# A change to a kernel

A Trainium2 kernel in raw Bass. Each change is traced through the code before it is run; then its result is given, and at the end why.

## The inputs

From the reference program:

~~~python
kernel_name = 'mk_gnn_ffn_d2_gnn_r8_8d4dd6'
~~~

The reference program's inputs, by name, type and shape:

~~~text
x: float32 [6250, 256]
src: int32 [206250]
dst: int32 [206250]
edge_attr_3: float32 [206250, 3]
L0_gnn_W: float32 [256, 256]
L0_gnn_a_src: float32 [8, 32]
L0_gnn_a_dst: float32 [8, 32]
L0_gnn_edge_W: float32 [256, 3]
L0_gnn_edge_b: float32 [256]
L0_gnn_bias: float32 [256]
L0_ffn_Wr: float32 [256, 8]
L0_ffn_br: float32 [8]
L0_ffn_ln_g: float32 [8, 256]
L0_ffn_ln_b: float32 [8, 256]
L0_ffn_W1: float32 [8, 256, 1024]
L0_ffn_b1: float32 [8, 1024]
L0_ffn_W2: float32 [8, 1024, 256]
L0_ffn_b2: float32 [8, 256]
L1_gnn_W: float32 [256, 256]
L1_gnn_attn_l: float32 [1, 8, 32]
L1_gnn_attn_r: float32 [1, 8, 32]
L1_gnn_bias: float32 [256]
L1_ffn_gate_w: float32 [256, 8]
L1_ffn_gate_b: float32 [8]
L1_ffn_w1: float32 [8, 256, 1024]
L1_ffn_b1: float32 [8, 1024]
L1_ffn_w2: float32 [8, 1024, 256]
L1_ffn_b2: float32 [8, 256]
~~~

## The kernel

This version passes the check below. Parts that the changes do not touch are left out, as marked.

~~~python
from contextlib import ExitStack
import numpy as np
import concourse.bass as bass
from concourse import mybir
F32 = mybir.dt.float32
BF16 = mybir.dt.bfloat16
I32 = mybir.dt.int32
I16 = mybir.dt.int16
ALU = mybir.AluOpType
ACT = mybir.ActivationFunctionType
AX_X = mybir.AxisListType.X
P = 128
N, D, E = 6250, 256, 206250
HEADS, DH = 8, 32
NT = -(-N // P)
NP = NT * P
ROW = D + HEADS
PROJ = D + 2 * HEADS
G = 512
CH = G // P
NG = -(-E // G)
GT = -(-NG // P)
E_FULL = (NG - 1) * G
E_LAST = E - E_FULL
W = GT * P
WIN = 32
K3 = 3 * WIN
SB = 13
COLS = SB * HEADS
BEHIND = 31
MAXSLOT = NG + (N - 1) // WIN
ST = 5
TL = ST * P
MAXSTEP = -(-(MAXSLOT - 3 * SB) // (2 * SB))
RING = 5
REC = 3 * G + 1
PARTS = 12
LINKS = 2 * SB + 2
PAD_DST = 100000
PAD16 = 30000
MASKED = -1.0e30
EPS = 1e-5
assert MAXSLOT <= (2 * MAXSTEP + 3) * SB and (2 * MAXSTEP + 4) * SB <= TL and PARTS * 8 == K3
def semaphores(nc, ctx, prefix):
    taken = []
    def retire():
        nc.clear_and_free_semaphores(taken)
        nc.all_engine_barrier()
    def sem(name):
        taken.append(nc.alloc_semaphore(prefix + name))
        return taken[-1]
    ctx.callback(retire)
    return sem
def hold(eng, sem, value, passed):
    eng.wait_ge(sem, value)
    eng.sem_inc(passed, 1)
def plan_phase(nc, io, dr):
    with ExitStack() as ctx:
        sb = lambda n, s, d: ctx.enter_context(nc.sbuf_tensor("pl_" + n, s, d))
        ps = lambda n, s: ctx.enter_context(nc.psum_tensor("pl_" + n, s, F32))
        sem = semaphores(nc, ctx, "pl_")
        FULL = GT - 1
        LEFT = NG - FULL * P
# ... lines 64 to 66 left out
        part = sb("part", [P, GT, PARTS, G], BF16)
# ... lines 68 to 93 left out
        s_in, s_end, s_attr, s_pad, s_const, s_z, s_dsp = (sem(n) for n in ("in", "end", "attr", "pad", "const", "z", "dsp"))
# ... lines 95 to 97 left out
        N_STORES = 8 + 2 + 2 + GT + GT + 2 * ST + 6
# ... lines 99 to 186 left out
        def _(pe):
            pe.wait_ge(s_const, 3)
            pe.wait_ge(s_row, 1)
            for n in range(5):
                mm = nc.tensor.matmul(ps_b[:, n, :], one[0:1, :], grow[0:1, n, :], start=True, stop=True)
            mm.then_inc(s_bc, 1)
        @block.vector
        def _(v):
            steps = [0]
            def done(ins):
                steps[0] += 1
                ins.then_inc(s_chain, 1)
                v.wait_ge(s_chain, steps[0])
            def tt(o, a, b, op):
                done(nc.vector.tensor_tensor(o, a, b, op))
            def ts(o, a, s1, s2, *ops):
                done(nc.vector.tensor_scalar(o, a, s1, s2, *ops))
            def whole(o, i, m, a):
                ts(o, i, m, a, ALU.mult, ALU.add)
                ts(o, o, 12582912.0, None, ALU.add)
                ts(o, o, -12582912.0, None, ALU.add)
# ... lines 208 to 213 left out
            FIRST, LAST, CUM, EXCL, LIN, LNK = 1, 5, 0, 2, 3, 4
# ... lines 215 to 253 left out
            def leftovers(t):
                v.wait_ge(s_hi, t + 1)
                seen = attr[:, t, :, :].rearrange("p e c -> p c e")
                nc.vector.tensor_tensor(seen, seen, part[:, t, 0:3, :], ALU.subtract).then_inc(s_res, 1)
            v.wait_ge(s_in, 32)
            nc.vector.tensor_scalar(d16[:, :, :], dst_i[:, :, :], float(PAD16), None, ALU.min).then_inc(s_d16, 1)
# ... lines 260 to 272 left out
def node_phase(nc, io, dr, layer):
    first = layer == 0
    with ExitStack() as ctx:
        sb = lambda n, s, d: ctx.enter_context(nc.sbuf_tensor(f"n{layer}_" + n, s, d))
        ps = lambda n, s: ctx.enter_context(nc.psum_tensor(f"n{layer}_" + n, s, F32))
        sem = semaphores(nc, ctx, f"n{layer}_")
        U = 7
# ... lines 280 to 292 left out
        ident = sb("ident", [P, P], F32)
# ... lines 294 to 304 left out
        ps_w = ps("ps_w", [P, 2, 512])
        s_x = [sem(f"x{c}") for c in range(U)]
        s_w, s_const, s_zero, s_stat, s_var, s_std, s_chain = (sem(n) for n in ("w", "const", "zero", "stat", "var", "std", "chain"))
        s_wt, s_wtr, s_wa, s_wrdy, s_amat, s_xg, s_xt, s_xts, s_h, s_row, s_p0, s_r1, s_p1, s_p2, s_a2, s_a2s = (
            sem(n) for n in ("wt", "wtr", "wa", "wrdy", "amat", "xg", "xt", "xts", "h", "row", "p0", "r1", "p1", "p2", "a2", "a2s"))
# ... lines 310 to 314 left out
        def _(sp):
# ... lines 316 to 329 left out
            for t in range(NT):
                k = t % U
                sp.wait_ge(s_row, t + 1)
                sp.dma_start(dr["table"][t * P:(t + 1) * P, :], row[:, k, 0:ROW]).then_inc(s_st[k], 16)
                if first:
                    sp.wait_ge(s_p2, t + 1)
# ... lines 336 to 344 left out
        def _(pool):
            nc.gpsimd.memset(ident[:, :], 0.0).then_inc(s_const, 1)
            nc.gpsimd.memset(amask[:, :, :], 1.0).then_inc(s_const, 1)
            pool.wait_ge(s_const, 2)
            nc.gpsimd.affine_select(out=ident[:, :], in_=ident[:, :], compare_op=ALU.not_equal, fill=1.0, base=0,
                                    pattern=[[-1, P]], channel_multiplier=1).then_inc(s_const, 1)
            nc.gpsimd.affine_select(out=amask[:, :, :], in_=amask[:, :, :], compare_op=ALU.is_ge, fill=0.0, base=0,
                                    pattern=[[P, 2], [-DH, HEADS]], channel_multiplier=1).then_inc(s_const, 1)
            pool.wait_ge(s_const, 4)
            nc.gpsimd.affine_select(out=amask[:, :, :], in_=amask[:, :, :], compare_op=ALU.is_ge, fill=0.0, base=DH - 1,
                                    pattern=[[-P, 2], [DH, HEADS]], channel_multiplier=-1).then_inc(s_const, 1)
            if first:
                for t in range(NT):
# ... lines 358 to 361 left out
        def _(pe):
            pe.wait_ge(s_const, 5)
            pe.wait_ge(s_w, 48)
            for o in range(2):
                for i in range(2):
                    mm = nc.tensor.transpose(ps_x[:, i, o * P:(o + 1) * P], w_in[:, o, i * P:(i + 1) * P], ident[:, :])
            mm.then_inc(s_wt, 1)
            pe.wait_ge(s_wtr, 1)
            pe.wait_ge(s_amat, 1)
            by_out = w_in if first else w_tr
            for i in range(2):
                for o in range(2):
                    mm = nc.tensor.matmul(ps_w[:, i, 0:2 * HEADS], by_out[:, o, i * P:(i + 1) * P], amat[:, o, :], start=(o == 0), stop=(o == 1))
            mm.then_inc(s_wa, 1)
            def turn(t):
                pe.wait_ge(s_xg, t + 1)
                if t >= 2:
                    pe.wait_ge(s_xts, t - 1)
                for c in range(2):
                    mm = nc.tensor.transpose(ps_x[:, t % 2, c * P:(c + 1) * P], xg[:, t % U, c * P:(c + 1) * P], ident[:, :])
                mm.then_inc(s_xt, 1)
            def project(t):
                pe.wait_ge(s_xts, t + 1)
                if t >= 2:
                    pe.wait_ge(s_row, t - 1)
                for c in range(2):
                    mm = nc.tensor.matmul(ps_h[:, t % 2, 0:PROJ], xt[:, t % U, c, :], w[:, c, :], start=(c == 0), stop=(c == 1))
                mm.then_inc(s_h, 1)
            turn(0)
            turn(1)
# ... lines 392 to 397 left out
        def _(act):
            act.wait_ge(s_wt, 1)
            if first:
                nc.scalar.copy(w[:, :, 0:D], ps_x[:, 0:2, 0:D]).then_inc(s_wtr, 1)
            else:
                nc.scalar.copy(w_tr[:, :, :], ps_x[:, 0:2, 0:D]).then_inc(s_wtr, 1)
                nc.scalar.copy(w[:, :, 0:D], w_in[:, :, :]).then_inc(s_wtr, 1)
            act.wait_ge(s_wa, 1)
            nc.scalar.copy(w[:, :, D:PROJ], ps_w[:, :, 0:2 * HEADS]).then_inc(s_wtr, 1)
            act.wait_ge(s_wtr, 2 if first else 3)
            act.sem_inc(s_wrdy, 1)
            act.wait_ge(s_var, 1)
            nc.scalar.activation(std[:, :], var[:, :], ACT.Sqrt, bias=eps[:, 0:1]).then_inc(s_std, 1)
            def copy_x(t):
                act.wait_ge(s_xt, t + 1)
                nc.scalar.copy(xt[:, t % U, :, :], ps_x[:, t % 2, 0:D].rearrange("p (c n) -> p c n", c=2)).then_inc(s_xts, 1)
            def copy_h(t):
                k = t % U
                act.wait_ge(s_h, t + 1)
                if t >= U:
                    act.wait_ge(s_st[k], n_st * (t // U))
                    act.wait_ge(s_r1 if first else s_a2, t - U + 1)
                if first:
                    nc.scalar.copy(hp[:, k, 0, :], ps_h[:, t % 2, 0:D]).then_inc(s_p0, 1)
                nc.scalar.copy(row[:, k, :], ps_h[:, t % 2, 0:PROJ]).then_inc(s_row, 1)
            copy_x(0)
            copy_x(1)
# ... lines 425 to 429 left out
        def _(v):
            steps = [0]
            def done(ins):
                steps[0] += 1
                ins.then_inc(s_chain, 1)
                v.wait_ge(s_chain, steps[0])
# ... lines 436 to 458 left out
            def normalise(t):
                if t >= U:
                    v.wait_ge(s_xt, t - U + 1)
                nc.vector.tensor_scalar(xg[:, t % U, :], xs[:, t, :], mean[:, t:t + 1], rstd[:, t:t + 1],
                                        ALU.subtract, ALU.mult).then_inc(s_xg, 1)
            def parts(t):
                k = t % U
                v.wait_ge(s_row, t + 1)
                v.wait_ge(s_p0, t + 1)
                if t >= U:
                    v.wait_ge(s_p2, t - U + 1)
                nc.vector.tensor_tensor(hr[:, k, :], row[:, k, 0:D], hp[:, k, 0, :], ALU.subtract).then_inc(s_r1, 1)
                v.wait_ge(s_r1, t + 1)
                nc.vector.tensor_copy(hp[:, k, 1, :], hr[:, k, :]).then_inc(s_p1, 1)
            def logits(t):
                v.wait_ge(s_row, t + 1)
                nc.vector.tensor_copy(a2f[:, t, :], row[:, t % U, ROW:PROJ]).then_inc(s_a2, 1)
            for t in range(3):
                normalise(t)
# ... lines 478 to 492 left out
def edge_phase(nc, io, dr, layer):
    first = layer == 0
    with ExitStack() as ctx:
        sb = lambda n, s, d: ctx.enter_context(nc.sbuf_tensor(f"e{layer}_" + n, s, d))
        ps = lambda n, s: ctx.enter_context(nc.psum_tensor(f"e{layer}_" + n, s, F32))
        sem = semaphores(nc, ctx, f"e{layer}_")
        OHW = SB * CH * WIN
        SELW = SB * WIN
        WIDE = 2 * COLS - HEADS
        KEEP = 6
        PAD_M = P - WIN
        ident = sb("ident", [P, P], F32)
# ... lines 505 to 515 left out
        oh = sb("oh", [P, 2, OHW + PAD_M], F32)
        sel = sb("sel", [P, 2, SELW + PAD_M], F32)
        at = sb("at", [K3, RING, 2, G], I16)
        ohT = sb("ohT", [K3, 2, G], BF16)
        rows = sb("rows", [P, 2, SB, CH, ROW], F32)
# ... lines 521 to 526 left out
        wT = sb("wT", [COLS, G], F32)
# ... lines 528 to 535 left out
        res = sb("res", [P, KEEP + 1, ROW], F32)
        cs = sb("cs", [P, ROW], F32)
        if first:
            hp = sb("hp", [K3, RING, D], BF16)
            w_st = sb("w_st", [4, D], F32)
            w_rest = sb("w_rest", [4, D], F32)
            w_part = sb("w_part", [4, 3, D], BF16)
            w_enc = sb("w_enc", [K3, D], BF16)
            adst = sb("adst", [P, 2], F32)
            hmask = sb("hmask", [P, 2, HEADS], F32)
            hwide = sb("hwide", [P, 2, WIDE], F32)
            encr = sb("encr", [P, 2, G], F32)
            u = sb("u", [P, 2, 2, G], F32)
            lk, fmax, near = sb("lk", [COLS, G], F32), sb("fmax", [COLS, G], F32), mx
            nodes, lags = miota, pm
            ps_enc = ps("ps_enc", [P, 512])
            ps_hd = ps("ps_hd", [P, 2, 512])
        else:
            aw = sb("aw", [K3, RING, WIDE], BF16)
            ps_k, ps_f, ps_i = ps("ps_k", [P, 512]), ps("ps_f", [P, 512]), ps("ps_i", [P, 512])
            lk, fmax, near = ps_k[0:COLS, :], ps_f[0:COLS, :], ps_f[0:COLS, :]
            nodes, lags = ps_i[:, 0:WIN], ps_i[:, WIN:2 * WIN]
        ps_X = ps("ps_X", [P, 512])
        ps_o = ps("ps_o", [P, 512])
        ps_w = ps("ps_w", [P, 2, CH, P])
        ps_s = ps("ps_s", [P, 512])
        s_nb, s_const, s_w, s_wp, s_we, s_init, s_ready = (sem(n) for n in ("nb", "const", "w", "wp", "we", "init", "ready"))
        s_ld = [sem(f"ld{r}") for r in range(RING)]
        s_ei, s_ns, s_fr, s_rows = ([sem(f"{n}{k}") for k in range(2)] for n in ("ei", "ns", "fr", "rows"))
        s_nid, s_dn, s_oht, s_enc, s_hd, s_relu, s_u, s_xa = (sem(n) for n in ("nid", "dn", "oht", "enc", "hd", "relu", "u", "xa"))
        s_X, s_y, s_lk, s_f, s_b, s_turn, s_q, s_f8, s_mr, s_mc, s_al, s_d, s_col, s_phi, s_phb, s_cf, s_m = (
            sem(n) for n in ("X", "y", "lk", "f", "b", "turn", "q", "f8", "mr", "mc", "al", "d", "col", "phi", "phb", "cf", "m"))
        s_z, s_exp, s_wt, s_wc, s_sc, s_cs, s_o, s_ev, s_out = (sem(n) for n in ("z", "exp", "wt", "wc", "sc", "cs", "o", "ev", "out"))
        s_pv, s_pp, s_pa, s_ps, s_pg = (sem(n) for n in ("pv", "pp", "pa", "ps", "pg"))
        N_LD = 32
        N_ROWS = 16 * SB * CH
        EV0, O0, OUT0 = 10, SB, 16
        CF, PH = 2 * COLS, 2 * COLS + 2
        PER = 2 if first else 1
        row_of = lambda tile: tile[0:1, :].rearrange("a (h x) -> a h x", h=HEADS)
        def ring(s):
            return s % 4 if s < 12 else 4
        def loads_of(b, s):
            return b * (3 * N_LD) + (s // 4 + 1) * N_LD if s < 12 else b * N_LD + N_LD
        def kept(s):
            return s % KEEP if s < 2 * KEEP else KEEP
        def since(s):
            return SB - KEEP if s < KEEP else KEEP if s < 2 * KEEP else SB
        def behind(s):
            return 5 if s < 4 else 4 if s < 12 else SB
        def steps_of(eng):
            eng.wait_ge(s_nb, 32)
            return eng.value_load(nbi[0:1, 0:1], min_val=1, max_val=MAXSTEP)
        block = ctx.enter_context(nc.Block())
        @block.sync
        def _(sp):
            sp.dma_start(nbi[0:1, :], dr["nblk"][:, :]).then_inc(s_nb, 16)
            sp.dma_start(tab[0:1, :], dr["blk"].rearrange("(a r) c -> a (r c)", a=1)).then_inc(s_nb, 16)
            if first:
                with nc.allow_non_contiguous_dma(reason="a 256 x 3 matrix and attention columns transposed, once"):
# ... lines 596 to 598 left out
            def entry(t):
                why = "the planning stage writes only groups and starts of windows that lie inside their arrays"
                _, vals = nc.values_load_multi_w_load_instructions(tab[0:1, bass.ds(t * 3, 3)], engines=[sp.engine], min_val=0, max_val=NP,
                                                                   skip_runtime_bounds_check_because=why)
                return [nc.s_assert_within(x, 0, NG - 1 if c == 0 else NP, skip_runtime_bounds_check_because=why) for c, x in enumerate(vals)]
            def tables(t, k):
                with nc.allow_non_contiguous_dma(reason="an edge's numbers go to the partition that its row goes to"):
                    sp.dma_start(eidx[:, k, :, :], dr["eslot"][bass.ds(t, SB), :, :].rearrange("t p c -> p t c")).then_inc(s_ei[k], 16)
                sp.dma_start(ns[:, k, :], dr["nsf"][bass.ds(t, SB + 1)].partition_broadcast(P)).then_inc(s_ns[k], 16)
            def flags(t, k):
                sp.dma_start(fr[:, k, :], dr["rec"][bass.ds(t, SB), :].unsqueeze(1).to_broadcast([SB, HEADS, REC])).then_inc(s_fr[k], 16)
                sp.dma_start(link[0:1, k, 0:HEADS * LINKS].rearrange("a (h x) -> a h x", h=HEADS)[:, :, 1:LINKS - 1],
                             dr["flg"][bass.ds(t, SB), :].rearrange("(a t) c -> a (t c)", a=1).unsqueeze(1).to_broadcast([1, HEADS, 2 * SB])
                             ).then_inc(s_fr[k], 16)
            def load(r, g, n):
                if first:
                    sp.dma_start(at[:, r, :, :].rearrange("q c e -> q (c e)"),
                                 dr["grp"][bass.ds(g, 1), :, :, :].rearrange("a m c e -> a m (c e)").to_broadcast([K3 // PARTS, PARTS, 2 * G])
                                 ).then_inc(s_ld[r], 16)
                    sp.dma_start(hp[:, r, :], dr["hp"][bass.ds(n, WIN), :, :].rearrange("n p d -> (n p) d")).then_inc(s_ld[r], 16)
                else:
                    sp.dma_start(at[:, r, 1, :], dr["grp"][bass.ds(g, 1), 0, 1, :].to_broadcast([K3, G])).then_inc(s_ld[r], 16)
                    with nc.allow_non_contiguous_dma(reason="eight logits of a node's three parts"):
                        sp.dma_start(aw[:, r, COLS - HEADS:COLS], dr["a2p"][bass.ds(n, WIN), :, :].rearrange("n p d -> (n p) d")).then_inc(s_ld[r], 16)
            def store(t, s, n):
                hold(sp, s_out, t * 16 - (32 * SB - OUT0), s_ps)
                hold(sp, s_ev, t - (BEHIND - 1 - EV0), s_ps)
                sp.dma_start(dr["agg"][bass.ds(n, WIN), :], res[0:WIN, kept((s - BEHIND) % SB), :]).then_inc(s_out, 16)
            sp.wait_ge(s_ready, 1)
            for b in range(2):
# ... lines 629 to 648 left out
            def phase(b, k):
                for s in range(SB):
                    t = b * SB + (2 * SB + s)
                    hold(sp, s_hd if first else s_xa, t * PER - (behind(s) - 1) * PER, s_ps)
                    g, n, back = entry(t)
                    load(ring(s), g, n)
                    store(t, s, back)
                    if s == 2:
                        hold(sp, s_z, b + 1, s_ps)
                        flags(t - 2, k)
                    if s == 6:
                        hold(sp, s_lk, b + 2, s_ps)
                        hold(sp, s_dn, b * 2 + 4, s_ps)
                        tables(t + (SB - 6), 1 - k)
# ... lines 663 to 674 left out
        def _(pool):
            nc.gpsimd.memset(ident[:, :], 0.0).then_inc(s_const, 1)
            nc.gpsimd.memset(one[:, :], 1.0).then_inc(s_const, 1)
            pool.wait_ge(s_const, 2)
# ... lines 679 to 686 left out
            if first:
                nc.gpsimd.memset(hmask[:, :, :], 1.0).then_inc(s_const, 1)
                pool.wait_ge(s_const, 7)
                nc.gpsimd.affine_select(out=hmask[:, :, :], in_=hmask[:, :, :], compare_op=ALU.is_ge, fill=0.0, base=0,
                                        pattern=[[P, 2], [-DH, HEADS]], channel_multiplier=1).then_inc(s_const, 1)
                pool.wait_ge(s_const, 8)
                nc.gpsimd.affine_select(out=hmask[:, :, :], in_=hmask[:, :, :], compare_op=ALU.is_ge, fill=0.0, base=DH - 1,
                                        pattern=[[-P, 2], [DH, HEADS]], channel_multiplier=-1).then_inc(s_const, 1)
            def gather(k, s):
                for j in range(CH):
                    pool.indirect_dma_start(rows[:, k, s, j, :], None, dr["table"][:, :],
                                            bass.IndirectOffsetOnAxis(eidx[:, k, s, j:j + 1], 0)).then_inc(s_rows[k], 16)
            for k in range(2):
                pool.wait_ge(s_ei[k], 16)
                for s in range(SB):
                    gather(k, s)
            steps = steps_of(pool)
            def phase(b, k, turn):
                hold(pool, s_ei[k], turn * 16 + 16, s_pg)
                for s in range(SB):
                    hold(pool, s_o, b * SB + (O0 + s + 1), s_pg)
                    gather(k, s)
            phase(0, 0, 1)
            with pool.Fori(0, steps) as i:
                phase(i * 2 + 1, 1, i + 1)
                phase(i * 2 + 2, 0, i + 2)
        @block.tensor
        def _(pe):
            pe.wait_ge(s_const, 9 if first else 6)
            pe.wait_ge(s_ready, 1)
            if first:
                pe.wait_ge(s_we, 16 * 9)
            pe.sem_inc(s_o, O0)
            def enc(b, s, h):
                t = b * SB + s
                free = not isinstance(t, int) or t > 0
# ... lines 723 to 732 left out
            def free_scores(b):
                if not (isinstance(b, int) and b == 0):
                    hold(pe, s_lk, b, s_pp)
            def score(b, s, h, last):
                if last:
                    hold(pe, s_u, (b * SB + s) * 2 + (h + 1), s_pp)
                nc.tensor.matmul(ps_X[0:COLS, :], hwide[:, h, COLS - HEADS * (s + 1):2 * COLS - HEADS * (s + 1)], u[:, par(s), h, :],
                                 start=(s == 0 and h == 0), stop=False, skip_group_check=True).then_inc(s_xa, 1)
            def score_owner(b, s):
                hold(pe, s_oht, b * SB + (s + 1), s_pp)
                nc.tensor.matmul(ps_X[0:COLS, :], aw[:, ring(s), COLS - HEADS * (s + 1):2 * COLS - HEADS * (s + 1)], ohT[:, par(s), :],
                                 start=(s == 0), stop=False, skip_group_check=True).then_inc(s_xa, 1)
            def products(b):
                for s in range(SB):
# ... lines 747 to 762 left out
            def logits(b):
                hold(pe, s_al, b + 1, s_pp)
                for j in range(CH):
                    mm = nc.tensor.matmul(ps_X[0:COLS, j * P:(j + 1) * P], alog[:, j, :], ident[:, :],
                                          start=False, stop=True, skip_group_check=True)
                mm.then_inc(s_X, 1)
            def turned(b):
                hold(pe, s_b, b + 1, s_pp)
                nc.tensor.transpose(ps_s[0:1, 0:COLS], bmax[:, 0:1], ident[0:COLS, 0:COLS])
                nc.tensor.transpose(ps_s[0:1, COLS:2 * COLS], bmax[:, G - 1:G], ident[0:COLS, 0:COLS]).then_inc(s_turn, 1)
            def columns(b):
                hold(pe, s_mc, b + 1, s_pp)
                for n in range(2):
                    nc.tensor.matmul(ps_s[0:COLS, CF + n:CF + n + 1], mcol[0:1, n, :], one[0:1, 0:1], start=True, stop=True)
                hold(pe, s_phi, b + 1, s_pp)
                nc.tensor.matmul(ps_s[:, PH:PH + HEADS], one[0:1, :], phi[0:1, :], start=True, stop=True).then_inc(s_col, 1)
            def weights(b, k):
                hold(pe, s_exp, b + 1, s_pp)
                for j in range(CH):
                    mm = nc.tensor.transpose(ps_w[:, k, j, 0:COLS], wT[:, j * P:(j + 1) * P], ident[0:COLS, 0:COLS])
                mm.then_inc(s_wt, 1)
            def total(b, k, s):
                t = b * SB + s
                hold(pe, s_sc, t + 1, s_pp)
                hold(pe, s_ev, t + EV0, s_pp)
                for j in range(CH):
                    at_j = (s * CH + j) * WIN
                    nc.tensor.matmul(ps_o[:, 0:ROW], oh[:, k, at_j:at_j + P], rows[:, k, s, j, :], start=(j == 0), stop=False)
                if s == 0:
                    hold(pe, s_cs, b * 2 + 2, s_pp)
                seen = cs[:, :] if s == 0 else res[:, kept(s - 1), :]
                nc.tensor.matmul(ps_o[:, 0:ROW], sel[:, k, s * WIN:s * WIN + P], seen, start=False, stop=True).then_inc(s_o, 1)
            def phase(b, k, pre, turn):
                m, n = b + 1, b + 2
                for s in range(SB):
                    total(b, k, s)
                    if pre and s == 2:
                        free_scores(n)
                    if first and pre:
                        for h in range(2):
                            enc(n, s, h)
                            if s >= 2:
                                score(n, s - 2, h, False)
                    if turn and s == 1:
                        logits(m)
                    if not first and pre and s >= 2:
                        score_owner(n, s - 2)
                    if turn and s == 4:
                        turned(m)
                    if turn and s == 7:
                        columns(m)
                    if turn and s == 10:
                        weights(m, 1 - k)
                if pre:
                    for s in range(SB - 2, SB):
                        if first:
                            score(n, s, 0, True)
                            score(n, s, 1, True)
                        else:
                            score_owner(n, s)
# ... lines 823 to 840 left out
        def _(act):
            act.wait_ge(s_ready, 1)
            act.sem_inc(s_ev, EV0)
            def relu(b, s):
                t = b * SB + s
                for h in range(2):
                    hold(act, s_enc, t * 2 + (h + 1), s_pa)
                    nc.scalar.activation(encr[:, h, :], ps_enc[:, :], ACT.Relu).then_inc(s_relu, 1)
            def sources(b, k, turn):
                hold(act, s_rows[k], turn * N_ROWS + N_ROWS, s_pa)
                nc.scalar.copy(alog[:, :, :].rearrange("p j (s h) -> p s j h", h=HEADS), rows[:, k, :, :, D:ROW]).then_inc(s_al, 1)
            def leak(b):
                hold(act, s_X, b + 1, s_pa)
                nc.scalar.activation(y[:, :], ps_X[0:COLS, :], ACT.Copy, scale=0.2).then_inc(s_y, 1)
            def fade(b):
                hold(act, s_d, b + 1, s_pa)
                nc.scalar.activation(phi[0:1, :], dphi[0:1, :], ACT.Exp).then_inc(s_phi, 1)
            def power(b):
                hold(act, s_z, b + 1, s_pa)
                nc.scalar.activation(wT[:, :], z[:, :], ACT.Exp).then_inc(s_exp, 1)
            def place(b, k):
                hold(act, s_wt, b + 1, s_pa)
                nc.scalar.copy(rows[:, k, :, :, D:ROW], ps_w[:, k, :, 0:COLS].rearrange("p j (s h) -> p s j h", h=HEADS)).then_inc(s_wc, 1)
            def evict(b, s):
                t = b * SB + s
                hold(act, s_o, t + (1 + O0), s_pa)
                if not isinstance(t, int) or t + BEHIND - 2 * SB + 1 >= since(s):
                    hold(act, s_out, t * 16 + 16 * (BEHIND - 2 * SB + 2 - since(s)), s_pa)
                nc.scalar.copy(res[0:WIN, kept(s), :], ps_o[0:WIN, 0:ROW]).then_inc(s_ev, 1)
            def phase(b, k, pre, turn, turns):
                m, n = b + 1, b + 2
                for s in range(SB):
                    evict(b, s)
                    if first and pre:
                        relu(n, s)
                    if turn and s == 1:
                        sources(m, 1 - k, turns)
                        leak(m)
                    if turn and s == 6:
                        fade(m)
                    if turn and s == 9:
                        power(m)
                    if turn and s == 10:
                        place(m, 1 - k)
            if first:
                for s in range(SB):
                    relu(0, s)
            sources(0, 0, 0)
# ... lines 889 to 903 left out
        def _(v):
            steps = [0]
            def done(ins):
                steps[0] += 1
                ins.then_inc(s_init, 1)
                v.wait_ge(s_init, steps[0])
# ... lines 910 to 937 left out
            def node_ids(b, k, turn):
                hold(v, s_ns[k], turn * 16 + 16, s_pv)
                nc.vector.tensor_scalar(nid[:, k, :], ns[0:K3, k, 1:SB + 1], q3[0:K3, 0:1], None, ALU.add).then_inc(s_nid, 1)
                hold(v, s_nid, b + 1, s_pv)
            def owners(b, k, s, p):
                t = b * SB + s
                hold(v, s_ld[ring(s)], loads_of(b, s), s_pv)
                if not isinstance(t, int) or t >= 2:
                    hold(v, s_hd if first else s_xa, t * PER - PER, s_pv)
                nc.vector.tensor_scalar(ohT[:, p, :], at[:, ring(s), 1, :], nid[:, k, s:s + 1], None, ALU.is_equal).then_inc(s_oht, 1)
            def products(b, s, p):
                t = b * SB + s
                for h in range(2):
                    hold(v, s_relu, t * 2 + (h + 1), s_pv)
                    hold(v, s_hd, t * 2 + (h + 1), s_pv)
                    if not isinstance(t, int) or t >= 2:
                        hold(v, s_xa, t * 2 + (h - 3), s_pv)
                    nc.vector.scalar_tensor_tensor(u[:, p, h, :], encr[:, h, :], adst[:, h:h + 1], ps_hd[:, h, :],
                                                   ALU.add, ALU.mult).then_inc(s_u, 1)
            def distances(b, k, turn):
                hold(v, s_ei[k], turn * 16 + 16, s_pv)
                hold(v, s_ns[k], turn * 16 + 16, s_pv)
                nc.vector.tensor_tensor(dn[:, :, :], eidx[:, k, :, CH:2 * CH], ns[:, k, 1:SB + 1].unsqueeze(2).to_broadcast([P, SB, CH]),
                                        ALU.subtract).then_inc(s_dn, 1)
                nc.vector.tensor_tensor(dd[:, :], ns[:, k, 1:SB + 1], ns[:, k, 0:SB], ALU.subtract).then_inc(s_dn, 1)
            def one_hots(b, k):
                hold(v, s_dn, b * 2 + 2, s_pv)
                nc.vector.tensor_tensor(oh[:, k, 0:OHW].rearrange("p (x m) -> p x m", m=WIN),
                                        dn[:, :, :].rearrange("p s j -> p (s j)").unsqueeze(2).to_broadcast([P, SB * CH, WIN]),
                                        nodes[:, :].unsqueeze(1).to_broadcast([P, SB * CH, WIN]), ALU.is_equal)
                nc.vector.tensor_tensor(sel[:, k, 0:SELW].rearrange("p (x m) -> p x m", m=WIN),
                                        dd[:, :].unsqueeze(2).to_broadcast([P, SB, WIN]),
                                        lags[:, :].unsqueeze(1).to_broadcast([P, SB, WIN]), ALU.is_equal)
            def largest(b):
                hold(v, s_y, b + 1, s_pv)
                nc.vector.tensor_tensor(lk[:, :], ps_X[0:COLS, :], y[:, :], ALU.max).then_inc(s_lk, 1)
            def runs_forth(b, k, turn):
                hold(v, s_fr[k], turn * 32 + 32, s_pv)
                hold(v, s_lk, b + 1, s_pv)
                nc.vector.tensor_tensor_scan(fmax[:, :], fr[:, k, 0:G], lk[:, :], 0.0, ALU.add, ALU.max).then_inc(s_f, 1)
            def runs_back(b, k):
                hold(v, s_f, b + 1, s_pv)
                nc.vector.tensor_tensor_scan(bmax[:, ::-1], fr[:, k, G:0:-1], fmax[:, ::-1], 0.0, ALU.add, ALU.max).then_inc(s_b, 1)
            def chain(b, k):
                nc.vector.tensor_copy(row_of(qrow)[:, :, 0], row_of(mrow)[:, :, LINKS - 2]).then_inc(s_q, 1)
                hold(v, s_turn, b + 1, s_pv)
                nc.vector.tensor_copy(row_of(qrow)[:, :, 1:LINKS - 1].rearrange("a h (s n) -> a n s h", n=2),
                                      ps_s[0:1, 0:2 * COLS].rearrange("a (n s h) -> a n s h", n=2, h=HEADS)).then_inc(s_q, 1)
                hold(v, s_q, b * 2 + 2, s_pv)
                nc.vector.tensor_tensor_scan(frow[0:1, :], link[0:1, k, 0:HEADS * LINKS], qrow[0:1, :], 0.0, ALU.add, ALU.max).then_inc(s_f8, 1)
# ... lines 988 to 994 left out
            def peaks(b, k):
                hold(v, s_col, b + 1, s_pv)
                nc.vector.tensor_copy(cf[:, :], ps_s[0:COLS, CF:CF + 2]).then_inc(s_cf, 1)
                hold(v, s_cf, b + 1, s_pv)
                nc.vector.scalar_tensor_tensor(near[:, :], fr[:, k, G + 1:2 * G + 1], cf[:, 0:1], bmax[:, :], ALU.add, ALU.max).then_inc(s_m, 1)
                hold(v, s_m, b * 2 + 1, s_pv)
                nc.vector.scalar_tensor_tensor(mx[:, :], fr[:, k, 2 * G + 1:REC], cf[:, 1:2], near[:, :], ALU.add, ALU.max).then_inc(s_m, 1)
                hold(v, s_m, b * 2 + 2, s_pv)
                nc.vector.tensor_tensor(z[:, :], lk[:, :], mx[:, :], ALU.subtract).then_inc(s_z, 1)
            def carried(b):
                hold(v, s_ev, b * SB + EV0, s_pv)
                last = kept(SB - 1)
                nc.vector.tensor_tensor(cs[0:WIN, 0:D].rearrange("p (h c) -> p h c", h=HEADS), res[0:WIN, last, 0:D].rearrange("p (h c) -> p h c", h=HEADS),
                                        ps_s[0:WIN, PH:PH + HEADS].unsqueeze(2).to_broadcast([WIN, HEADS, DH]), ALU.mult).then_inc(s_cs, 1)
                nc.vector.tensor_tensor(cs[0:WIN, D:ROW], res[0:WIN, last, D:ROW], ps_s[0:WIN, PH:PH + HEADS], ALU.mult).then_inc(s_cs, 1)
            def scaled(b, k, s):
                if s == 0:
                    hold(v, s_wc, b + 1, s_pv)
                part = rows[:, k, s, :, 0:D].rearrange("p j (h c) -> p j h c", h=HEADS)
                nc.vector.tensor_tensor(part, part, ps_w[:, k, :, s * HEADS:(s + 1) * HEADS].unsqueeze(3).to_broadcast([P, CH, HEADS, DH]), ALU.mult).then_inc(s_sc, 1)
            ahead = 1 if first else 0
            def phase(b, k, pre, turn, turns, next_turns):
                m, n = b + 1, b + 2
                if pre:
                    node_ids(n, k, next_turns)
                if first and pre:
                    owners(n, k, 0, par(0))
                carried(b)
                for s in range(SB):
                    if s + 2 < SB:
                        scaled(b, k, s + 2)
                    elif turn:
                        scaled(m, 1 - k, s + 2 - SB)
                    if pre and s + ahead < SB:
                        owners(n, k, s + ahead, par(s + ahead))
                    if first and pre:
                        products(n, s, par(s))
                    if turn and s == 0:
                        distances(m, 1 - k, turns)
                    if turn and s == 1:
                        largest(m)
                    if turn and s == 2:
                        runs_forth(m, 1 - k, turns)
                    if turn and s == 3:
                        runs_back(m, 1 - k)
                    if turn and s == 5:
                        chain(m, 1 - k)
                    if turn and s == 8:
                        peaks(m, 1 - k)
                    if turn and s == 9:
                        one_hots(m, 1 - k)
# ... lines 1046 to 1078 left out
TB = 256
SUB = TB // P
EXP, FF = 8, 1024
FC = FF // P
DC = D // P
CAP = -(-(5 * N) // (4 * EXP))
R = 7
XW = D + 2
FMAX = 3.4028234e38
def max_blocks(top):
    return (top * N + EXP * (TB - 1)) // TB
def ffn_phases(nc, io, dr, layer, src, rows_in, out):
    first = layer == 0
# ... lines 1092 to 1099 left out
    with ExitStack() as outer:
        keep = lambda n, s, d: outer.enter_context(nc.sbuf_tensor(f"f{layer}_" + n, s, d))
        tab_i = keep("tab_i", [1, n_tab], I32)
        cnt_i = keep("cnt_i", [1, 4], I32)
        with ExitStack() as ctx:
            sb = lambda n, s, d: ctx.enter_context(nc.sbuf_tensor(f"r{layer}_" + n, s, d))
            ps = lambda n, s: ctx.enter_context(nc.psum_tensor(f"r{layer}_" + n, s, F32))
# ... lines 1107 to 1116 left out
            ident = sb("ident", [P, P], F32)
# ... lines 1118 to 1127 left out
            oh = sb("oh", [P, 2, NT, EXP], F32)
# ... lines 1129 to 1148 left out
            s_kept, s_w1 = sem("kept"), sem("w1")
# ... lines 1150 to 1154 left out
                def keep_rows(c):
                    sp.dma_start(rows_in[c * R * P:(c + 1) * R * P, :].rearrange("(t p) d -> p t d", p=P),
                                 xs[:, c * R:(c + 1) * R, :]).then_inc(s_kept, 16)
# ... lines 1158 to 1185 left out
            def _(pool):
                nc.gpsimd.memset(ident[:, :], 0.0).then_inc(s_const, 1)
                nc.gpsimd.memset(upper[:, :], 1.0).then_inc(s_const, 1)
                nc.gpsimd.memset(allone[:, :], 1.0).then_inc(s_const, 1)
# ... lines 1190 to 1205 left out
                if first:
                    for t in range(NT):
                        if t % R == 0:
                            pool.wait_ge(s_w1, t // R + 1)
                        pool.indirect_dma_start(xb[:, :], bass.IndirectOffsetOnAxis(slot_i[:, 1, t:t + 1], 0),
                                                xt[:, t, :], None).then_inc(s_sc, 16)
                    pool.wait_ge(s_sc, 16 * NT)
                else:
                    for c in range(R):
                        pool.wait_ge(s_top[c], 16 * R)
            @block.tensor
            def _(pe):
                pe.wait_ge(s_const, 8)
                pe.wait_ge(s_w, 48)
                def turn(i, k):
                    hold(pe, s_xg, i * R + (k + 1), s_pp)
                    hold(pe, s_xT, i * R + (k + 1), s_pp)
                    for c in range(DC):
                        mm = nc.tensor.transpose(ps_x[:, pslot(k), c * P:(c + 1) * P], xg[:, k, c * P:(c + 1) * P], ident[:, :])
                    mm.then_inc(s_t, 1)
                def logits(i, k):
                    hold(pe, s_xT, i * R + (k + 3), s_pp)
                    for c in range(DC):
                        mm = nc.tensor.matmul(ps_l[:, bass.ds(i * R + k, 1), :], xT[:, k, c, :], wr[:, c, :], start=(c == 0), stop=(c == DC - 1))
                    mm.then_inc(s_l, 1)
                with pe.Fori(0, NT // R) as i:
                    turn(i, 0)
# ... lines 1233 to 1239 left out
                nc.tensor.matmul(ps_c[:, 0, 0:NT * EXP], upper[:, :], picks, start=True, stop=True)
                nc.tensor.matmul(ps_c[:, 1, 0:NT * EXP], allone[:, :], picks, start=True, stop=True).then_inc(s_cnt, 1)
            @block.scalar
            def _(act):
# ... lines 1244 to 1249 left out
                with act.Fori(0, NT // R) as i:
                    for k in range(R):
                        hold(act, s_t, i * R + (k + R + 1), s_pa)
                        nc.scalar.copy(xT[:, k, :, :], ps_x[:, pslot(k), 0:D].rearrange("p (c n) -> p c n", c=DC)).then_inc(s_xT, 1)
                act.wait_ge(s_soft, 1)
                nc.scalar.activation(pr[:, :, :], tmp[:, :, :], ACT.Exp).then_inc(s_exp, 1)
            @block.vector
            def _(v):
                steps = [0]
                def done(ins):
                    steps[0] += 1
                    ins.then_inc(s_chain, 1)
                    v.wait_ge(s_chain, steps[0])
                def tt(o, a, b, op):
                    done(nc.vector.tensor_tensor(o, a, b, op))
                def ts(o, a, s1, s2, *ops):
                    done(nc.vector.tensor_scalar(o, a, s1, s2, *ops))
# ... lines 1267 to 1287 left out
                def stats(t0, count):
                    v.wait_ge(s_stat, count)
                    m, var, d = lnv[:, 0, :], lnv[:, 1, :], lnv[:, 2, :]
                    tt(m, st[:, :, 1], st[:, :, 4], ALU.add)
                    ts(m, m, 0.5, None, ALU.mult)
                    tt(d, st[:, :, 1], st[:, :, 4], ALU.subtract)
                    done(nc.vector.scalar_tensor_tensor(d, d, 0.25, d, ALU.mult, ALU.mult))
                    tt(var, st[:, :, 2], st[:, :, 5], ALU.add)
                    done(nc.vector.scalar_tensor_tensor(var, var, 1.0 / D, d, ALU.mult, ALU.add))
                    v.sem_inc(s_var, 1)
                    v.wait_ge(s_std, t0)
                    done(nc.vector.reciprocal(lnv[:, 4, :], lnv[:, 3, :]))
# ... lines 1300 to 1328 left out
                def red(o, i, op):
                    done(nc.vector.tensor_reduce(o, i, AX_X, op))
                red(c1[:, 0, :], lg[:, :, :], ALU.max)
                tt(tmp[:, :, :], lg[:, :, :], wide(c1[:, 0, :]), ALU.subtract)
                v.sem_inc(s_soft, 1)
                v.wait_ge(s_exp, 1)
                red(c1[:, 1, :], pr[:, :, :], ALU.add)
                done(nc.vector.reciprocal(c1[:, 2, :], c1[:, 1, :]))
# ... lines 1337 to 1401 left out
        with ExitStack() as ctx:
            sb = lambda n, s, d: ctx.enter_context(nc.sbuf_tensor(f"x{layer}_" + n, s, d))
            ps = lambda n, s: ctx.enter_context(nc.psum_tensor(f"x{layer}_" + n, s, F32))
            sem = semaphores(nc, ctx, f"x{layer}_")
            ident = sb("ident", [P, P], F32)
# ... lines 1407 to 1417 left out
            wt = sb("wt", [P, 2, SUB], F32)
# ... lines 1419 to 1439 left out
                def load(b, k):
                    e = sp.value_load(tab_i[0:1, bass.ds(b, 1)], min_val=0, max_val=EXP - 1)
                    one = lambda name: io[name][bass.ds(e, 1)]
                    sp.dma_start(xin[:, k, :, :], xb[bass.ds(b * TB, TB), :].rearrange("(s p) d -> p s d", p=P)).then_inc(s_ldx[k], 16)
                    if first:
                        sp.dma_start(lng[:, k, :], one("L0_ffn_ln_g").rearrange("a (p c) -> (a p) c", c=DC)).then_inc(s_ldx[k], 16)
                        sp.dma_start(lnb[:, k, :], one("L0_ffn_ln_b").rearrange("a (p c) -> (a p) c", c=DC)).then_inc(s_ldx[k], 16)
                    sp.dma_start(w1[:, k, :, :], one(names["w1"]).rearrange("a (p c) f -> (a p) c f", c=DC)).then_inc(s_ldw[k], 16)
                    sp.dma_start(w2[:, k, :, :], one(names["w2"]).rearrange("a (p j) d -> (a p) j d", j=FC)).then_inc(s_ldw[k], 16)
                    sp.dma_start(b1[:, k, :], one(names["b1"]).rearrange("a (p j) -> (a p) j", j=FC)).then_inc(s_ldw[k], 16)
                    sp.dma_start(b2[:, k, :], one(names["b2"]).rearrange("a d -> (a d)").partition_broadcast(P)).then_inc(s_ldw[k], 16)
# ... lines 1451 to 1490 left out
                def turn(k):
                    for c in range(DC):
                        for s in range(SUB):
                            mm = nc.tensor.transpose(ps_x[:, c, s * P:(s + 1) * P],
                                                     xin[:, k, s, 0:D].rearrange("p (m c) -> p c m", c=DC)[:, c, :], ident[:, :])
                    mm.then_inc(s_t, 1)
# ... lines 1497 to 1520 left out
            def _(act):
                act.sem_inc(s_act, 4)
                pairs = act.value_load(cnt_i[0:1, 0:1], min_val=1, max_val=(nblk_max + 1) // 2)
                with act.Fori(0, pairs) as i:
                    for k in range(2):
                        for j in range(FC):
                            hold(act, s_h, i * (2 * FC) + (k * FC + j + 1), s_pa)
                            nc.scalar.activation(hT[:, k, j, :], ps_h[:, j % 4, 0:TB], ACT.Gelu if first else ACT.Relu,
                                                 bias=b1[:, k, j:j + 1]).then_inc(s_act, 1)
            @block.vector
            def _(v):
                def affine(k):
                    for c in range(DC):
                        if first:
                            ins = nc.vector.tensor_scalar(xT[:, k, c, :], ps_x[:, c, :], lng[:, k, c:c + 1], lnb[:, k, c:c + 1],
                                                          ALU.mult, ALU.add)
                        else:
                            ins = nc.vector.tensor_copy(xT[:, k, c, :], ps_x[:, c, :])
                    ins.then_inc(s_xT, 1)
                def rows_of(k, noted):
                    nc.vector.scalar_tensor_tensor(idf[:, 0, :], xin[:, k, :, D], 0.0, spare[:, :], ALU.is_equal, ALU.mult).then_inc(s_ix, 1)
                    hold(v, s_ix, noted + 1, s_pv)
                    nc.vector.scalar_tensor_tensor(idf[:, 1, :], xin[:, k, :, D], -1.0, idf[:, 0, :], ALU.add, ALU.add).then_inc(s_ix, 1)
                    hold(v, s_ix, noted + 2, s_pv)
                    nc.vector.tensor_copy(wt[:, k, :], xin[:, k, :, D + 1]).then_inc(s_ix, 1)
                    nc.vector.tensor_copy(idx[:, k, :], idf[:, 1, :]).then_inc(s_ix, 1)
# ... lines 1547 to 1588 left out
def scratch(nc):
    dr = {}
    for name, shape, dt in (("dsp", [NG, 2, G], I32), ("grp", [NG, PARTS, 2, G], I16), ("eslot", [TL, P, 2 * CH], I32),
                            ("rec", [TL, REC], BF16), ("blk", [TL + BEHIND, 3], I32), ("nsf", [1 + TL], F32),
                            ("flg", [TL, 2], F32), ("nblk", [1, 4], I32),
                            ("table", [NP, ROW], F32), ("hp", [NP + WIN, 3, D], BF16), ("a2p", [NP + WIN, 3, HEADS], BF16),
                            ("agg", [NP + WIN, ROW], F32), ("x2", [NP + TB, D], F32), ("x3", [NP + TB, D], F32),
                            ("xb", [(max_blocks(2) + 4) * TB + 2 * P, XW], F32)):
        dr[name] = nc.dram_tensor("sc_" + name, shape, dt).ap()
    return dr
def build(nc, io, out):
    dr = scratch(nc)
    plan_phase(nc, io, dr)
    node_phase(nc, io, dr, 0)
    edge_phase(nc, io, dr, 0)
    ffn_phases(nc, io, dr, 0, io["x"], dr["x2"], dr["x2"])
    node_phase(nc, io, dr, 1)
    edge_phase(nc, io, dr, 1)
    ffn_phases(nc, io, dr, 1, dr["x2"], dr["x3"], out)
_INS = ["x", "src", "dst", "edge_attr_3", "L0_gnn_W", "L0_gnn_a_src", "L0_gnn_a_dst", "L0_gnn_edge_W", "L0_gnn_edge_b",
# ... lines 1609 to 1611 left out
def kernel(**inputs):
# ... lines 1613 to 1616 left out
    for name in _INS:
        a = np.ascontiguousarray(inputs[name])
        arrays[f"in_{name}_dram"] = a
        io[name] = nc.dram_tensor(f"in_{name}_dram", a.shape, mybir.dt.from_np(a.dtype), kind="ExternalInput").ap()
    out = nc.dram_tensor("out_0_dram", (N, D), F32, kind="ExternalOutput").ap()
# ... lines 1622 to 1625 left out
~~~

## The check

Each version is built for the chip and then run in the instruction-level simulator with its race detector on. The run must end, and the outputs must be finite and agree with the reference within bounds. A version can fail by a data race, a semaphore race, a deadlock, NaN or inf, wrong values, a read of memory that it has not written, or a refusal by the build. The simulator fills memory that was never written with NaN and refuses most reads of bytes that still belong to an earlier tile. The race detector takes semaphore waits and drains, with what follows from them, as order. Queue order serves between TensorE's matmuls and transposes, except in the row-tile case below; on another engine it does not order a compute instruction's write after an earlier compute instruction's read, whatever the distance. It also counts as data races, when nothing orders them, two engines on one PSUM bank and 32-partition quadrant, reads included; two matmuls from different row tiles of one tiling mode into one bank and quadrant; and two Pool instructions in which different Q7 cores both read or both write the same 16 partitions, the cores being counted from each operand's start partition. A wait on an engine's compute instruction covers its earlier compute instructions. Most reads of SBUF or PSUM bytes last written under another tensor's name are refused, padding included.

## Change 1, to the kernel above

~~~diff
--- before.py
+++ after.py
@@ -565,18 +565,21 @@
         s_nid, s_dn, s_oht, s_enc, s_hd, s_relu, s_u, s_xa = (sem(n) for n in ("nid", "dn", "oht", "enc", "hd", "relu", "u", "xa"))
         s_X, s_y, s_lk, s_f, s_b, s_turn, s_q, s_f8, s_mr, s_mc, s_al, s_d, s_col, s_phi, s_phb, s_cf, s_m = (
             sem(n) for n in ("X", "y", "lk", "f", "b", "turn", "q", "f8", "mr", "mc", "al", "d", "col", "phi", "phb", "cf", "m"))
-        s_z, s_exp, s_wt, s_wc, s_sc, s_cs, s_o, s_ev, s_out = (sem(n) for n in ("z", "exp", "wt", "wc", "sc", "cs", "o", "ev", "out"))
+        s_z, s_exp, s_wt, s_wc, s_sc, s_cs, s_o, s_ev, s_out, s_used = (sem(n) for n in ("z", "exp", "wt", "wc", "sc", "cs", "o", "ev", "out", "used"))
         s_pv, s_pp, s_pa, s_ps, s_pg = (sem(n) for n in ("pv", "pp", "pa", "ps", "pg"))
         N_LD = 32
         N_ROWS = 16 * SB * CH
         EV0, O0, OUT0 = 10, SB, 16
-        CF, PH = 2 * COLS, 2 * COLS + 2
+        CF, PH, ACC = 2 * COLS, 2 * COLS + 2, 2 * COLS + 16
+        assert PH + HEADS <= ACC and ACC + ROW <= 512
         PER = 2 if first else 1
         row_of = lambda tile: tile[0:1, :].rearrange("a (h x) -> a h x", h=HEADS)
         def ring(s):
             return s % 4 if s < 12 else 4
         def loads_of(b, s):
             return b * (3 * N_LD) + (s // 4 + 1) * N_LD if s < 12 else b * N_LD + N_LD
+        def sums(k, s):
+            return ps_s[:, ACC:ACC + ROW] if (k * SB + s) % 2 else ps_o[:, 0:ROW]
         def kept(s):
             return s % KEEP if s < 2 * KEEP else KEEP
         def since(s):
@@ -704,7 +707,7 @@
             def phase(b, k, turn):
                 hold(pool, s_ei[k], turn * 16 + 16, s_pg)
                 for s in range(SB):
-                    hold(pool, s_o, b * SB + (O0 + s + 1), s_pg)
+                    hold(pool, s_used, b * SB + (s + 1), s_pg)
                     gather(k, s)
             phase(0, 0, 1)
             with pool.Fori(0, steps) as i:
@@ -784,14 +787,15 @@
             def total(b, k, s):
                 t = b * SB + s
                 hold(pe, s_sc, t + 1, s_pp)
-                hold(pe, s_ev, t + EV0, s_pp)
                 for j in range(CH):
                     at_j = (s * CH + j) * WIN
-                    nc.tensor.matmul(ps_o[:, 0:ROW], oh[:, k, at_j:at_j + P], rows[:, k, s, j, :], start=(j == 0), stop=False)
+                    mm = nc.tensor.matmul(sums(k, s), oh[:, k, at_j:at_j + P], rows[:, k, s, j, :], start=(j == 0), stop=False)
+                mm.then_inc(s_used, 1)
                 if s == 0:
                     hold(pe, s_cs, b * 2 + 2, s_pp)
+                hold(pe, s_ev, t + EV0, s_pp)
                 seen = cs[:, :] if s == 0 else res[:, kept(s - 1), :]
-                nc.tensor.matmul(ps_o[:, 0:ROW], sel[:, k, s * WIN:s * WIN + P], seen, start=False, stop=True).then_inc(s_o, 1)
+                nc.tensor.matmul(sums(k, s), sel[:, k, s * WIN:s * WIN + P], seen, start=False, stop=True).then_inc(s_o, 1)
             def phase(b, k, pre, turn):
                 m, n = b + 1, b + 2
                 for s in range(SB):
@@ -861,16 +865,16 @@
             def place(b, k):
                 hold(act, s_wt, b + 1, s_pa)
                 nc.scalar.copy(rows[:, k, :, :, D:ROW], ps_w[:, k, :, 0:COLS].rearrange("p j (s h) -> p s j h", h=HEADS)).then_inc(s_wc, 1)
-            def evict(b, s):
+            def evict(b, k, s):
                 t = b * SB + s
                 hold(act, s_o, t + (1 + O0), s_pa)
                 if not isinstance(t, int) or t + BEHIND - 2 * SB + 1 >= since(s):
                     hold(act, s_out, t * 16 + 16 * (BEHIND - 2 * SB + 2 - since(s)), s_pa)
-                nc.scalar.copy(res[0:WIN, kept(s), :], ps_o[0:WIN, 0:ROW]).then_inc(s_ev, 1)
+                nc.scalar.copy(res[0:WIN, kept(s), :], sums(k, s)[0:WIN, :]).then_inc(s_ev, 1)
             def phase(b, k, pre, turn, turns):
                 m, n = b + 1, b + 2
                 for s in range(SB):
-                    evict(b, s)
+                    evict(b, k, s)
                     if first and pre:
                         relu(n, s)
                     if turn and s == 1:
~~~

### Trace

1. The hunks, in order.
- Hunk 1: adds the semaphore `s_used`; adds `ACC = 2 * COLS + 16` with an assert; adds `sums(k, s)`, which returns `ps_s[:, ACC:ACC + ROW]` when `k * SB + s` is odd and `ps_o[:, 0:ROW]` otherwise.
- Hunk 2: the Pool `gather` into `rows[:, k, s]` is held on `s_used` at `b * SB + (s + 1)` in place of `s_o`.
- Hunk 3: in `total`, the four `oh` matmuls write `sums(k, s)` and the last increments `s_used`; the `s_ev` hold moves below them, before the `sel` matmul, which also writes `sums(k, s)`.
- Hunk 4: `evict` takes `k` and copies out of `sums(k, s)[0:WIN, :]`; the call in `phase` passes `k`.

2. Does the new region fit? `COLS = 13 * 8 = 104`, so `CF = 208`, `PH = 210`, `ACC = 224`; `ROW = 264`. The assert gives 218 <= 224 and 488 <= 512, both true. `ps_s` is `[P, 512]` fp32, 2048 bytes a partition. The Trainium skill, page "PSUM — Partial Sum Buffer", gives a bank as 2 KiB per partition, so `ps_s` has the size of one bank. The sums take bytes 896 to 1952 of it, the `turned` outputs bytes 0 to 832, the `columns` outputs bytes 832 to 872. No PSUM tensor is added. A matmul output of 264 fp32 columns is within one bank, and ScalarE may read PSUM. The operands are legal.

3. Does the parity alternate across blocks? `SB = 13` is odd. Block 0 has k = 0: s = 0 goes to `ps_o`, s = 1 to `ps_s`, s = 12 to `ps_o`. Block 1 has k = 1: s = 0 gives 13, `ps_s`; s = 1 gives 14, `ps_o`; s = 12 gives 25, `ps_s`. Block 2 has k = 0 again: s = 0 gives `ps_o`. With the pairing of the Pool loop (`phase(i * 2 + 1, 1, ...)`, `phase(i * 2 + 2, 0, ...)`), k is b mod 2 and the parity equals that of t = 13b + s. The TensorE and ScalarE driver lines are left out. Consecutive t use different banks.

4. Is a sum region overwritten before its eviction? `act.sem_inc(s_ev, EV0)` starts `s_ev` at 10, and the eviction of t raises it to 10 + t + 1. The `oh` matmuls of t reuse the region of t - 2. Ahead of them on TensorE stands the hold of `total(t - 1)`: `hold(pe, s_ev, t + EV0, s_pp)` with value t - 1 + 10, met only once evictions 0 to t - 2 are complete. For t = 2 the value is 11, eviction 0; for t = 14 it is 23, eviction 12. That hold closes the write-after-read. Within `total(t)`, the `sel` matmul reads `res[:, kept(s - 1), :]` after the hold at t + 10, which is eviction t - 1. The eviction of t waits `hold(act, s_o, t + (1 + O0), s_pa)`, met by the `sel` matmul of t, and every column it reads was written under the same tensor name by the `start=True` matmul. This chain is ordered.

5. Does `s_used` protect `rows`? It starts at 0 and `total(t)` raises it to t + 1. Pool waits for `b * SB + (s + 1)`: 1 at t = 0, 13 at t = 12, 14 at t = 13. The increment sits on the last of the four matmuls that read `rows[:, k, s, j, :]`; the `sel` matmul reads `cs` or `res`, not `rows`. The page cited in step 2 states that matmuls start and complete in program order, so the increment covers all four. VectorE's `scaled` write to the slot precedes them through `hold(pe, s_sc, t + 1, s_pp)`, and `place` precedes `scaled` through `s_wc`. The gather is safe, and no wait cycle is added, since the increment comes earlier than the `s_o` one did.

6. Can `start=True` matmuls in `ps_s` break the accumulation? `turned` and `columns` are issued in `phase` after `total(b, k, s)` returns, so no such matmul falls between the opening `oh` matmul and the closing `sel` matmul of one group. They clear bits, not data, and each group reopens with `start=(j == 0)`. The values survive.

7. Who else touches the bank of `ps_s`? The check counts two engines on one bank and quadrant as a race, reads included, and the same page reports collisions at disjoint columns too. The `oh` operand is `oh[:, k, at_j:at_j + P]`, 128 columns, so the matmul writes all four quadrants. VectorE's `carried(b)` reads `ps_s[0:WIN, PH:PH + HEADS]`, quadrant 0, after `hold(v, s_ev, b * SB + EV0, s_pv)`.
- b = 0: s = 0 writes `ps_o`; the `sel` matmul waits `hold(pe, s_cs, 2)`, so s = 1 in `ps_s` follows both reads. Ordered.
- b = 1, k = 1, s = 0: t = 13 writes `ps_s`. The `oh` matmuls now wait only on `s_sc` at 14, and the `s_cs` hold at 4 comes after them. `s_sc` reaches 14 through `scaled(m, 1 - k, s + 2 - SB)` at s = 11 of VectorE's phase 0, which is before `carried(1)` in its stream. `carried(1)` waits on `s_ev` at 23, eviction 12, which follows the `sel` matmul of t = 12 and nothing of t = 13. Neither side waits on the other, so the TensorE write and the VectorE read of quadrant 0 are unordered.

8. Is there an earlier case inside phase 0? `turned(1)` is issued after `total` at s = 4 and increments `s_turn` to 2. `chain(1, 1)` at VectorE's s = 5 does `hold(v, s_turn, b + 1, s_pv)` and then copies `ps_s[0:1, 0:2 * COLS]`. The next TensorE work is `total(0, 0, 5)`, t = 5, odd, writing `ps_s`. It waits on `s_sc` at 6, raised by `scaled(b, k, s + 2)` at VectorE's s = 3, before `chain`. VectorE's preceding instruction at s = 5 is `scaled` for slot 7, which holds on nothing for s other than 0; `owners` and `products` hold on loads, `s_hd`, `s_xa` and `s_relu`. In layer 0, `products(n, 5, ...)` holds on `s_hd` for slot 5, whose increment is in the lines of `enc` that are left out; it may place `chain` after `total` at s = 5. Even then the eviction of t = 5 reads `ps_s[0:WIN]` on ScalarE after its holds on `s_o` and `s_out`, and no printed wait in `products` or `chain` ties the VectorE copy to it through `s_ev`. This pair is a likely earlier conflict but rests partly on unseen lines, so step 7 carries the finding.

9. Remaining places. `peaks` copies `ps_s[0:COLS, CF:CF + 2]` at VectorE's s = 8 after `s_col`, raised by `columns` after `total` at s = 7. In phase 0 the eviction of t = 7 reads `ps_s` on ScalarE after its holds on `s_o` and `s_out`, and `total` at t = 9 waits on `s_sc` at 10, raised at VectorE's s = 7, before `peaks`: further pairs on that bank with no printed order. `turned` in phase 1 follows t = 17, whose region is `ps_s`, and writes quadrant 0 with only `hold(pe, s_b, ...)` while ScalarE may still be evicting t = 17. The final calls of `evict`, if any stand outside `phase`, are in lines left out.

10. Weighing. Space, operands, the `s_used` counts, the region reuse and the accumulation bits all close. The bank of `ps_s` is now written by TensorE and read by ScalarE on every odd t, while VectorE's `chain`, `peaks` and `carried` read it under waits that were built for `turned` and `columns` only. The lack of order at t = 13 against `carried(1)` follows from printed lines and holds on every schedule, and the pairs in phase 0 may be met sooner and are of the same kind. No deadlock or wrong value ranks ahead of it. The forecast is a data race, a PSUM bank conflict on `ps_s` in the first edge phase.

Verdict before the run: it fails with a data race (chance of passing: 5 in 100).

### Result

The version failed with a data race.

~~~text
PsumBankConflict: PSUM bank conflict (core 0): PE WRITE(e0_ps_s) and the earlier DVE READ(e0_ps_s) both use PSUM bank 7, partitions 0-31, and nothing orders them: the earlier instruction is DVE instruction #459 and engine PE is only synchronized with DVE instructions through #457.
Prior Instruction I-10449 : DVE TensorCopy out=[dt.float32@e0_qrow_set+1:[[224, 1], [1, 2], [2, 13], [28, 8]]] in=[dt.float32@e0_ps_s_set:[[512, 1], [1, 208]]]  update:S[e0_q]++1
Current Instruction I-6691 :  PE Matmult out=[dt.float32@e0_ps_s_set+224:[[512, 128], [1, 264]]] in=[dt.float32@e0_rows_set+7392:[[27456, 128], [1, 264]], dt.float32@e0_oh_set+896:[[3520, 128], [1, 128]]] start_tensor_calc=True stop_tensor_calc=False tile_size=(128, 128) tile_position=(0, 0) 
~~~

## Trying a fix

Step 8 found it: DVE #459 is `chain`'s 208-column copy from `e0_ps_s`. The PE operand offset 896 means s = 7, j = 0, and engine PE is synchronized with DVE only through #457. A repair must keep odd sums off `ps_s` between `turned` and `peaks`, and at `carried`.

~~~diff
--- before.py
+++ after.py
@@ -572,4 +572,5 @@
         EV0, O0, OUT0 = 10, SB, 16
         CF, PH, ACC = 2 * COLS, 2 * COLS + 2, 2 * COLS + 16
+        APART = (1, 3, 11)
         assert PH + HEADS <= ACC and ACC + ROW <= 512
         PER = 2 if first else 1
@@ -580,5 +581,5 @@
             return b * (3 * N_LD) + (s // 4 + 1) * N_LD if s < 12 else b * N_LD + N_LD
         def sums(k, s):
-            return ps_s[:, ACC:ACC + ROW] if (k * SB + s) % 2 else ps_o[:, 0:ROW]
+            return ps_s[:, ACC:ACC + ROW] if s in APART else ps_o[:, 0:ROW]
         def kept(s):
             return s % KEEP if s < 2 * KEEP else KEEP
@@ -787,5 +788,8 @@
             def total(b, k, s):
                 t = b * SB + s
+                early = s in APART or s - 1 in APART
                 hold(pe, s_sc, t + 1, s_pp)
+                if not early:
+                    hold(pe, s_ev, t + EV0, s_pp)
                 for j in range(CH):
                     at_j = (s * CH + j) * WIN
@@ -794,5 +798,6 @@
                 if s == 0:
                     hold(pe, s_cs, b * 2 + 2, s_pp)
-                hold(pe, s_ev, t + EV0, s_pp)
+                if early:
+                    hold(pe, s_ev, t + EV0, s_pp)
                 seen = cs[:, :] if s == 0 else res[:, kept(s - 1), :]
                 nc.tensor.matmul(sums(k, s), sel[:, k, s * WIN:s * WIN + P], seen, start=False, stop=True).then_inc(s_o, 1)
~~~

Slots 1 and 3 follow `carried` through `s_cs` and are evicted before `turned`; slot 11's `s_sc` wait covers `peaks`, and the next `carried` waits for its eviction. Slots that reuse the previous slot's bank wait for `s_ev` first, so no bank is overwritten early. Each total keeps one `s_ev` hold. The remaining risk is an access to `ps_s` in left-out lines; no new wait cycle appears, so a pass is likely. Chance of passing: 86 in 100.

The patched version passed the check.

The run confirms that the reported conflict is gone and that the check finds no other; the patched version was not run on a chip. It cures the fault, but slots 0 and 5 to 10 again wait for the previous eviction before their `oh` matmuls. "Step 8 found it" is wrong on the pair: step 8 took t = 5. "A repair must keep odd sums off `ps_s`" is too strong: waits could order them.

## Why change 1 failed

The Trainium skill, page "PSUM — Partial Sum Buffer", gives the rule: two engines on one bank and quadrant need an order even at disjoint columns, here 0 to 207 against 224 to 487. It reports status 1004 and wrong reads on overlap, so a chip is exposed too. Before the change only `turned` and `columns` wrote `ps_s` in the printed code; `columns` holds on `s_mc`, likely raised in the left-out end of `chain`.

The trace in hindsight. Step 7 named the right cause, the shared bank of `ps_s`, but another pair, t = 13 against `carried(1)` (not run; absent from the patched version). The reported pair, `chain` against s = 7, was never traced.

Step 8, "a likely earlier conflict", is false in layer 0, the case it traced: `products` holds on `s_relu` for slot 5, `relu` follows `evict` on ScalarE, and `evict` waits on `s_o`, so both accesses of t = 5 precede `chain`. Step 9, "no printed order", is false in layer 0 for the eviction of t = 7: the `s_relu` hold for slot 8 covers it before `peaks`. Its t = 9 and `turned` pairs are not run and depend on left-out `enc`; the patched version has neither, since slots 9 and 4 sum in `ps_o`.

To carry over. When a change puts a new matmul output into spare columns of a PSUM bank that is already in use, pair every new access, the matmul writes and the reads that evict them, with each access of another engine to that bank and quadrant, reads included. Go on in both directions until a wait orders the two, past the nearest pair. Disjoint columns in one bank and quadrant give no protection.
